# A change to a kernel

A Trainium2 kernel in raw Bass. Each change is traced through the code before it is run; then its result is given, and at the end why.

## The inputs

From the reference program:

~~~python
kernel_name = 'mk_seq_postln_d1_jaxref_r8_51db84'
~~~

The reference program's inputs, by name, type and shape:

~~~text
L0_attn_x: float32 [4, 1024, 128]
L0_attn_g_ln: float32 [128]
L0_attn_W_q: float32 [128, 128]
L0_attn_W_k: float32 [128, 128]
L0_attn_W_v: float32 [128, 256]
L0_attn_W_g: float32 [128, 256]
L0_attn_W_r: float32 [128, 128]
L0_attn_xl_u: float32 [128]
L0_attn_xl_v: float32 [128]
L0_attn_W_o: float32 [256, 128]
L0_ffn_wqkv: float32 [2, 128, 1536]
L0_ffn_q_scale: float32 [2, 64]
L0_ffn_k_scale: float32 [2, 64]
L0_ffn_wo: float32 [2, 512, 128]
L0_ffn_ln_g: float32 [2, 128]
L0_ffn_ln_b: float32 [2, 128]
L0_ffn_w1: float32 [2, 128, 682]
L0_ffn_b1: float32 [2, 682]
L0_ffn_w2: float32 [2, 341, 128]
L0_ffn_b2: float32 [2, 128]
~~~

## The kernel

This version passes the check below. Parts that the changes do not touch are left out, as marked.

~~~python
from contextlib import ExitStack
import numpy as np
import concourse.bass as bass
from concourse import mybir
F32 = mybir.dt.float32
F32R = mybir.dt.float32r
BF16 = mybir.dt.bfloat16
ALU = mybir.AluOpType
ACT = mybir.ActivationFunctionType
AX = mybir.AxisListType
P = 128
B, T, D = 4, 1024, 128
NT = T // P
CH = 512
NC = T // CH
TC = CH // P
V = 256
VC = V // P
L = 2
H, DH = 8, 64
HH = DH // 2
INNER = H * DH
W = 64
HID = int(D * 4 * 2 / 3)
HCH = [(0, 128), (128, 128), (256, HID - 256)]
FIRST = 1
TAU = float(np.float32(D) ** np.float32(0.5))
MASKED = -1e30
QUADS = [(i, q) for i in range(NT) for q in range((i + 4) // 4)]
LOOP_SEMAPHORES = (
# ... lines 31 to 45 left out
def constants():
# ... lines 47 to 64 left out
    ident = np.eye(P, dtype=f)
# ... lines 66 to 69 left out
    own, before = c <= wi, c >= wi
# ... lines 71 to 75 left out
    masks = np.stack([np.tile(a, (1, 4)) for a in masks], 1).astype(f)
    return {"c_rel": rel, "c_rot": np.ascontiguousarray(rot), "c_ident": ident, "c_centre": centre,
            "c_causal": causal, "c_masks": masks}
def build(nc, a, out):
    ctx = ExitStack()
    with ctx:
        def sem(name):
            return ctx.enter_context(nc.semaphore(name))
        loop_semaphores = {name: sem(name) for name in LOOP_SEMAPHORES}
        counted = loop_semaphores.get
        def sb(name, shape, dt=F32, stack=None):
            return (stack or ctx).enter_context(nc.sbuf_tensor(name, shape, dt))
        ps = ctx.enter_context(nc.psum_tensor("ps", [P, 8, CH], F32))
        XS = sb("XS", [P, 2 * B, T + 1])
        ident = sb("ident", [P, P])
# ... lines 91 to 93 left out
        mhalf = sb("mhalf", [P, 16])
# ... lines 95 to 105 left out
        tcos = sb("tcos", [P, L, NT, 2, DH])
        tsin = sb("tsin", [P, L, NT, 2, DH])
# ... lines 108 to 113 left out
        KEYF, QSIN, QCOS = rel[:, 0, :], rel[:, 1, :], rel[:, 2, :]
# ... lines 115 to 131 left out
        XR = sb("XR", [P, T], stack=sa)
        XT = sb("XT", [P, T], stack=sa)
        QA = sb("QA", [P, T], stack=sa)
        QB = sb("QB", [P, T], stack=sa)
# ... lines 136 to 143 left out
        UT = sb("UT", [P, NC, CH], stack=sa)
# ... lines 145 to 190 left out
            def _(sp):
                for dst, src in map_loads:
                    sp.dma_start(dst, src).then_inc(s_maps, 16)
                for s in loop_semaphores.values():
                    sp.sem_inc(s, FIRST)
            @block.scalar
            def _(act):
                act.dma_start(xin[:].unsqueeze(1), x_dram[:, 0:1]).then_inc(x_in, 16)
                for dst, src in first_loads:
                    act.dma_start(dst, src).then_inc(s_load, 16)
            @block.gpsimd
            def _(pool):
                nc.gpsimd.memset(XS[:, :, 0:1], 0.0).then_inc(s_init, 1)
                nc.gpsimd.memset(mhalf[:], -0.5).then_inc(s_init, 1)
                nc.gpsimd.memset(mean1[:], 1.0 / P).then_inc(s_init, 1)
                pool.wait_ge(s_init, 3)
# ... lines 207 to 215 left out
        SLOT = {4: (0, 1), 5: (2, 3), 6: (4, 5), 7: (6, 7)}
        NQ = len(QUADS)
# ... lines 218 to 225 left out
            def _(sp):
                for dst, src in later_loads:
                    sp.dma_start(dst, src).then_inc(s_load2, 16)
                def load_tokens(b):
                    sp.wait_ge(raw_t, FIRST + b)
                    sp.wait_ge(xn_r, FIRST + b)
                    sp.dma_start(xin[:].unsqueeze(1), x_dram[:, bass.ds(b, 1)]).then_inc(x_in, 16)
                load_tokens(1)
                sp.wait_ge(q_split, 1)
                sp.dma_start(wqkv[:], a["L0_ffn_wqkv"][1]).then_inc(s_rest, 16)
                with sp.Fori(2, B) as b:
                    load_tokens(b)
            @block.gpsimd
            def _(pool):
                def token_scale(b):
                    pool.wait_ge(ms_r, FIRST + 1 + b)
                    nc.gpsimd.tensor_tensor(xrs[:], xms[:, 1, :], mhalf[:, 0:NT], ALU.pow).then_inc(rx_r, 1)
                def position_queries(b):
                    pool.wait_ge(m_r, FIRST + 2 + b * 2)
                    nc.gpsimd.tensor_tensor(QB[:], m1[:], m2[:], ALU.add).then_inc(qb_r, 1)
                def rstd(c, b):
                    pool.wait_ge(var_r, FIRST + 1 + c + b * NC)
                    nc.gpsimd.tensor_tensor(yrs[:], yvar[:], mhalf[:, 0:TC], ALU.pow).then_inc(rstd_r, 1)
                def batch(b, more):
                    if more:
                        token_scale(b + 1)
                    rstd(0, b)
                    if more:
                        position_queries(b + 1)
                    rstd(1, b)
                def prepare(l):
                    for qk in range(2):
                        for tab, out_t in ((0, tcos), (1, tsin)):
                            nc.gpsimd.tensor_tensor(out_t[:, l, :, qk, :], rot[:, :, 2 * qk + tab, :],
                                                    qks[:, l, qk:qk + 1, :].to_broadcast([P, NT, DH]), ALU.mult)
                    nc.gpsimd.tensor_tensor(w1[:, l, :], w1[:, l, :], lnv[:, l, 0:1].to_broadcast([P, 2 * HID]),
                                            ALU.mult).then_inc(s_w1, 1)
                    pool.wait_ge(s_w1, l + 1)
                    parts = [(wqkv[:], wqkv_main[:, l, :], wqkv_rest[:, l, :]), (w1[:, l, :], w1_main[:, l, :], w1_rest[:, l, :]),
                             (w2[:, l, 0:2, :], w2_main[:, l, 0:2, :], w2_rest[:, l, 0:2, :])]
                    for n, (whole, main, rest) in enumerate(parts):
                        nc.gpsimd.tensor_copy(main, whole).then_inc(w_split, 1)
                        pool.wait_ge(w_split, len(parts) * l + n + 1)
                        nc.gpsimd.tensor_tensor(rest, whole, main.bitcast(F32), ALU.subtract).then_inc(q_split, 1)
                token_scale(0)
                position_queries(0)
                pool.wait_ge(s_load2, 16 * len(later_loads))
                pool.wait_ge(s_c1, 1)
                prepare(0)
                with pool.Fori(0, B - 1) as b:
                    batch(b, True)
                pool.wait_ge(s_rest, 16)
                prepare(1)
                batch(B - 1, False)
# ... lines 280 to 615 left out
        sf.__enter__()
        ffn(nc, sem, counted, lambda name, shape, dt=F32, stack=None: sb(name, shape, dt, stack or sf), ps, XS, ident, identb, centre, mean1, mhalf, masksb, wqkv_main, wqkv_rest, wo, w1_main, w1_rest, w2_main,
            w2_rest, c1, b2,
            tcos, tsin, x_r)
        sf.close()
        finish(nc, sem, counted, sb, ps, XS, ident, mhalf, out)
def ffn(nc, sem, counted, sb, ps, XS, ident, identb, centre, mean1, mhalf, masksb, wqkv_main, wqkv_rest, wo, w1_main, w1_rest, w2_main,
            w2_rest, c1, b2,
        tcos, tsin, x_r):
    X1 = sb("X1", [P, B, T + 1])
    VB = sb("VB", [P, 4, H, DH + 1])
    VA = sb("VA", [P, 4, H, DH + 1])
    qT = sb("qT", [P, H, P])
    kT = sb("kT", [P, 2, H // 2, 3, W])
    hid = sb("hid", [P, 3, CH])
    with ExitStack() as turn:
        hT = sb("hT", [P, CH], stack=turn)
        hT_main = sb("hT_main", [P, 2, CH], F32R, turn)
        hT_rest = sb("hT_rest", [P, 2, CH], F32R, turn)
# ... lines 635 to 648 left out
        h2 = sb("h2", [P, 2, CH], stack=turn)
# ... lines 650 to 659 left out
    ini = sem("ffn_buffers_set")
# ... lines 661 to 671 left out
        "hn_main_ready", "hn_rest_ready", "w1_done", "gelu_ready", "hidden_ready", "hidden_main_ready",
        "hidden_rest_ready", "w2_done"))
    BQ, BV, BT, BS, BP = 0, 2, 3, 5, 7
    def due(v):
        return not isinstance(v, int) or v > FIRST
    def tiles(t):
        return t // NT, t % NT
    def loops(eng, step, lead):
        for t in range(-lead, 0):
            step(0, t, NT)
        with eng.Fori(0, B - 1) as b:
            for t in range(NT):
                step(b, t, 2 * NT)
        for t in range(NT):
            step(B - 1, t, NT)
    for l in range(L):
        with nc.Block() as block:
            n0 = l * B * NT
            def cnt(b, t, per=1, k=0):
                return b * (NT * per) + (FIRST + (n0 + t) * per + k)
            def chunk(b, t, per=1, k=0):
                return b * (NC * per) + (FIRST + (l * B * NC + t // TC) * per + k)
            @block.gpsimd
            def _(pool):
                if l == 0:
                    nc.gpsimd.memset(VA[:, :, :, 0:DH], 0.0).then_inc(ini, 1)
                    nc.gpsimd.memset(VA[:, :, :, DH:DH + 1], 1.0).then_inc(ini, 1)
                    nc.gpsimd.memset(VB[:, :, :, DH:DH + 1], 1.0).then_inc(ini, 1)
                    nc.gpsimd.memset(kT[:], 0.0).then_inc(ini, 1)
                    nc.gpsimd.memset(qT[:], 0.0).then_inc(ini, 1)
                    nc.gpsimd.memset(X1[:, :, 0:1], 0.0).then_inc(ini, 1)
                    pool.wait_ge(ini, 6)
                def split(b, t):
                    c = t // TC % NC
                    pool.wait_ge(hm_r, chunk(b, t, 1, 1))
                    nc.gpsimd.tensor_tensor(hT_rest[:, c, :], hT[:], hT_main[:, c, :].bitcast(F32),
                                            ALU.subtract).then_inc(h_r, 1)
                def step(b, t, end):
                    if t == -4:
                        split(b, 0)
                    j = t + 5
                    if j % TC == 0 and j < end:
                        split(b, j)
                    j = t + 4
                    if j < end:
                        pool.wait_ge(rc_r, cnt(b, j, 1, 1))
                        pool.wait_ge(rs_r, cnt(b, j, 2, 2))
                        if due(cnt(b, j)):
                            pool.wait_ge(qkn_r, cnt(b, j))
                        nc.gpsimd.tensor_tensor(qkr[:], rc[:], rs[:], ALU.add).then_inc(add_r, 1)
                        pool.wait_ge(ssr, cnt(b, j, 1, 1))
                        nc.gpsimd.tensor_tensor(rn16[:, j % 2, :], ss16[:, j % 2, :], mhalf[:], ALU.pow).then_inc(rn_r, 1)
                loops(pool, step, 4)
            @block.scalar
            def _(act):
                if l == 0:
                    act.wait_ge(ini, 6)
                def shift(b, t):
                    db, tt = tiles(t)
                    c = tt // TC
                    g = b * NC + (FIRST + l * B * NC + db * NC + c)
                    act.wait_ge(x_r, g + 1)
                    if due(cnt(b, t - TC)):
                        act.wait_ge(qk_mm, cnt(b, t - TC))
                        act.wait_ge(v_mm, cnt(b, t - TC))
                    if due(chunk(b, t)):
                        act.wait_ge(h_r, chunk(b, t))
                    src = b + (l * B + db)
                    lo, up = (0, D // 2), (D // 2, D)
                    nc.scalar.activation(hT[lo[0]:lo[1]].unsqueeze(1),
                                         XS[lo[0]:lo[1], bass.ds(src, 1), 1 + c * CH:1 + (c + 1) * CH], ACT.Copy).then_inc(hs_r, 1)
                    nc.scalar.activation(hT[up[0]:up[1]].unsqueeze(1),
                                         XS[up[0]:up[1], bass.ds(src, 1), c * CH:(c + 1) * CH], ACT.Copy).then_inc(hs_r, 1)
                    act.wait_ge(hs_r, chunk(b, t, 2, 2))
                    nc.scalar.activation(hT_main[:, c, :], hT[:], ACT.Copy).then_inc(hm_r, 1)
# ... lines 747 to 750 left out
                def step(b, t, end):
                    if t == -4:
                        shift(b, 0)
                    j = t + 5
                    if j % TC == 0 and j < end:
                        shift(b, j)
                    j = t + 2
                    if 0 <= j < end:
                        qp = ps[:, BT, :].rearrange("p (h n) -> p h n", n=P)
                        kp = ps[:, BT + 1, :].rearrange("p (h s n) -> p h s n", s=2, n=W)
                        act.wait_ge(tq_mm, cnt(b, j, 1, 1))
                        nc.scalar.activation(qT[0:DH, 0:H:2, :], qp[0:DH], ACT.Copy).then_inc(qT_r, 1)
                        act.wait_ge(tk_mm, cnt(b, j, 1, 1))
                        nc.scalar.activation(kT[:, j % 2, :, 0:3:2, :], kp, ACT.Copy).then_inc(kT_r, 1)
                        nc.scalar.activation(qT[DH:P, 1:H:2, :], qp[DH:P], ACT.Copy).then_inc(qT_r, 1)
                    j = t + 1
                    if 0 <= j < end:
                        keep_pT(b, j, 0)
                    j = t + 2
                    if 0 <= j < end:
                        nc.scalar.activation(kT[:, (j + 1) % 2, :, 1:2, :], kp[:, :, 1:2, :], ACT.Copy).then_inc(kT_r, 1)
                    j = t + 3
                    if 0 <= j < end:
                        act.wait_ge(v_mm, cnt(b, j, 1, 1))
                        if due(cnt(b, j - 2, 2)):
                            act.wait_ge(pv_mm, cnt(b, j - 2, 2))
                        v = ps[:, BV, :].rearrange("p (h d) -> p h d", h=H)
                        nc.scalar.activation(VB[:, j % 4, :, 0:DH], v, ACT.Copy).then_inc(v_r, 1)
                        nc.scalar.activation(VA[0:W, j % 4, :, 0:DH], v[0:W], ACT.Copy).then_inc(v_r, 1)
                        nc.scalar.activation(VA[W:P, (j + 1) % 4, :, 0:DH], v[W:P], ACT.Copy).then_inc(v_r, 1)
                    j = t + 1
                    if 0 <= j < end:
                        keep_pT(b, j, 1)
                    j = t + 4
                    if j < end:
                        act.wait_ge(rc_r, cnt(b, j, 1, 1))
                        act.wait_ge(rs_r, cnt(b, j, 2, 2))
                        if due(cnt(b, j)):
                            act.wait_ge(ssr, cnt(b, j))
                        nc.scalar.activation(sq[:], ps[:, BQ:BQ + 2, :], ACT.Square).then_inc(sq_r, 1)
                    if t >= 0:
                        act.wait_ge(ot_mm, cnt(b, t, 1, 1))
                        nc.scalar.activation(oT[:], ps[:, BP, :].rearrange("p (m n) -> p m n", n=P), ACT.Copy).then_inc(ot_r, 1)
                    for f in range(2):
                        j = t + 2
                        if 0 <= j < end:
                            act.wait_ge(sub_r, cnt(b, j, 2, f + 1))
                            p = prb[:, j % 2, 4 * f:4 * f + 4, :]
                            nc.scalar.activation(p, p, ACT.Exp).then_inc(e_r, 1)
                loops(act, step, 4)
            @block.vector
            def _(dve):
                if l == 0:
                    dve.wait_ge(ini, 6)
                def largest_off(b, j, f):
                    dve.wait_ge(s_mm, cnt(b, j, 2, f + 1))
                    s = ps[:, BS + f, :].rearrange("p (h n) -> p h n", n=P)
                    m = mx[:, f, 0:4]
                    nc.vector.tensor_reduce(m, s, AX.X, ALU.max).then_inc(mx_r, 1)
                    dve.wait_ge(mx_r, cnt(b, j, 2, f + 1))
                    nc.vector.tensor_tensor(prb[:, j % 2, 4 * f:4 * f + 4, :], s,
                                            m.unsqueeze(2).to_broadcast([P, 4, P]), ALU.subtract).then_inc(sub_r, 1)
                def step(b, t, end):
                    j = t + 4
                    if j < end:
                        tt = j % NT
                        qk = ps[:, BQ:BQ + 2, :].rearrange("p a (h d) -> p a h d", h=H)
                        dve.wait_ge(qk_mm, cnt(b, j, 1, 1))
                        if due(cnt(b, j)):
                            dve.wait_ge(add_r, cnt(b, j))
                        nc.vector.tensor_tensor(rc[:].rearrange("p a (h d) -> p a h d", h=H), qk,
                                                tcos[:, l, tt].unsqueeze(2).to_broadcast([P, 2, H, DH]),
                                                ALU.mult).then_inc(rc_r, 1)
                        ro = rs[:].rearrange("p a (h d) -> p a h d", h=H)
                        for f in range(2):
                            i0, o0 = f * HH, (1 - f) * HH
                            nc.vector.tensor_tensor(
                                ro[:, :, :, o0:o0 + HH], qk[:, :, :, i0:i0 + HH],
                                tsin[:, l, tt, :, i0:i0 + HH].unsqueeze(2).to_broadcast([P, 2, H, HH]),
                                ALU.mult).then_inc(rs_r, 1)
                    j = t + 3
                    if 0 <= j < end:
                        dve.wait_ge(add_r, cnt(b, j, 1, 1))
                        dve.wait_ge(rn_r, cnt(b, j, 1, 1))
                        nc.vector.tensor_tensor(qkn[:, j % 2].rearrange("p a (h d) -> p (a h) d", h=H),
                                                qkr[:].rearrange("p a (h d) -> p (a h) d", h=H),
                                                rn16[:, j % 2, :].unsqueeze(2).to_broadcast([P, 16, DH]),
                                                ALU.mult).then_inc(qkn_r, 1)
                    j = t + 2
                    if 0 <= j < end:
                        largest_off(b, j, 0)
                    j = t + 2
                    if 0 <= j < end:
                        largest_off(b, j, 1)
                    j = t + 4
                    if j < end:
                        r = ss16[:, j % 2, :]
                        dve.wait_ge(sq_r, cnt(b, j, 1, 1))
                        nc.vector.tensor_reduce(r, sq[:].rearrange("p a (h d) -> p (a h) d", h=H), AX.X, ALU.add).then_inc(ss_own, 1)
                        dve.wait_ge(ss_own, cnt(b, j, 1, 1))
                        nc.vector.tensor_scalar(r, r, 1e-24, None, ALU.max).then_inc(ssr, 1)
                    j = t + 1
                    if 0 <= j < end:
                        for f in range(2):
                            dve.wait_ge(pv_mm, cnt(b, j, 2, f + 1))
                            o = ps[:, BT + f, 0:4 * (DH + 1)].rearrange("p (h d) -> p h d", h=4)
                            r = oinv[:, 4 * f:4 * f + 4]
                            nc.vector.reciprocal(r.unsqueeze(2), o[:, :, DH:DH + 1]).then_inc(oi_r, 1)
                            dve.wait_ge(oi_r, cnt(b, j, 2, f + 1))
                            nc.vector.tensor_tensor(on[:, f:H:2, :], o[:, :, 0:DH],
                                                    r.unsqueeze(2).to_broadcast([P, 4, DH]), ALU.mult).then_inc(on_r, 1)
                    if t >= 0:
                        dve.wait_ge(wo_mm, cnt(b, t, 1, 1))
                        nc.vector.tensor_tensor(X1[:, bass.ds(b, 1), 1 + t * P:1 + (t + 1) * P],
                                                ps[:, BV:BV + 1, 0:P],
                                                XS[:, bass.ds(b + l * B, 1), 1 + t * P:1 + (t + 1) * P],
                                                ALU.add).then_inc(x1_r, 1)
                loops(dve, step, 4)
            @block.tensor
            def _(pe):
                if l == 0:
                    pe.wait_ge(ini, 6)
                def project(j, bank, m):
                    at_h = (j % NT) // TC, slice(j % TC * P, (j % TC + 1) * P)
                    main, rest = hT_main[:, at_h[0], at_h[1]], hT_rest[:, at_h[0], at_h[1]]
                    w = slice(m * INNER, (m + 1) * INNER)
                    nc.tensor.matmul(ps[:, bank, :], rest, wqkv_main[:, l, w], start=True, stop=False)
                    nc.tensor.matmul(ps[:, bank, :], main, wqkv_rest[:, l, w], start=False, stop=False)
                    return nc.tensor.matmul(ps[:, bank, :], main, wqkv_main[:, l, w], start=False, stop=True)
                def step(b, t, end):
                    j = t + 4
                    if j < end:
# ... lines 883 to 970 left out
        with nc.Block() as block:
            g0 = l * B * NC
            BC, BW2 = 6, 7
            def at(b, c, per=1, k=0):
                return b * (NC * per) + (FIRST + (g0 + c) * per + k)
            def rounds(eng, step, lead):
                for c in range(-lead, 0):
                    step(0, c, NC)
                with eng.Fori(0, B - 1) as b:
                    for c in range(NC):
                        step(b, c, 2 * NC)
                for c in range(NC):
                    step(B - 1, c, NC)
            @block.gpsimd
            def _(pool):
                def step(b, c, end):
                    j = c + 2
                    if j < end:
                        pool.wait_ge(hv_r, at(b, j, 1, 1))
                        nc.gpsimd.tensor_tensor(hrs[:], hvar[:], mhalf[:, 0:TC], ALU.pow).then_inc(hr_r, 1)
                    j = c + 1
                    if 0 <= j < end:
                        for k in range(3):
                            pool.wait_ge(hidm_r, at(b, j, 3, k + 1))
                            nc.gpsimd.tensor_tensor(hid_rest[:, j % 2, k, :], hid[:, k, :],
                                                    hid_main[:, j % 2, k, :].bitcast(F32), ALU.subtract).then_inc(hidx_r, 1)
                rounds(pool, step, 2)
            @block.scalar
            def _(act):
                def gelu(b, j, k):
                    m = HCH[k][1]
                    act.wait_ge(w1_mm, at(b, j, 3, k + 1))
                    if due(at(b, j, 3, k - 2)):
                        act.wait_ge(hid_r, at(b, j, 3, k - 2))
                    nc.scalar.activation(gel[0:m, k, :], ps[0:m, 2 * k + 1, :], ACT.Gelu,
                                         bias=c1[0:m, l, 3 + k:4 + k]).then_inc(ge_r, 1)
                def main_of_hidden(b, j, k):
                    act.wait_ge(hid_r, at(b, j, 3, k + 1))
                    if due(at(b, j - 1)):
                        act.wait_ge(w2_mm, at(b, j - 1))
                    nc.scalar.activation(hid_main[:, j % 2, k, :], hid[:, k, :], ACT.Copy).then_inc(hidm_r, 1)
                def step(b, c, end):
                    ahead, mid = c + 2 < end, 0 <= c + 1 < end
                    if ahead:
                        j = c + 2
                        r = j % NC
                        x = bass.ds(b + j // NC, 1)
                        act.wait_ge(x1_r, b * NT + (FIRST + l * B * NT + (j + 1) * TC))
                        if due(at(b, j - 1)):
                            act.wait_ge(ce_mm, at(b, j - 1))
                        nc.scalar.activation(h2[0:D // 2, r:r + 1, :], X1[0:D // 2, x, 1 + r * CH:1 + (r + 1) * CH],
                                             ACT.Copy).then_inc(h2_r, 1)
                        nc.scalar.activation(h2[D // 2:D, r:r + 1, :], X1[D // 2:D, x, r * CH:(r + 1) * CH],
                                             ACT.Copy).then_inc(h2_r, 1)
                    if mid:
                        gelu(b, c + 1, 0)
                    if ahead:
                        act.wait_ge(ce_mm, at(b, j, 1, 1))
                        if due(at(b, j - 1)):
                            act.wait_ge(hn_r, at(b, j - 1))
                        nc.scalar.activation(hc[:, j % 2, :], ps[:, BC, :], ACT.Copy).then_inc(hc_r, 1)
                        nc.scalar.activation(hsq[:], ps[:, BC, :], ACT.Square).then_inc(hc_r, 1)
                    if mid:
                        main_of_hidden(b, c + 1, 0)
                        gelu(b, c + 1, 1)
                        main_of_hidden(b, c + 1, 1)
                        gelu(b, c + 1, 2)
                    if ahead:
                        act.wait_ge(hn_r, at(b, j, 1, 1))
                        nc.scalar.activation(hn_main[:, j % 2, :], hn[:], ACT.Copy).then_inc(hnm_r, 1)
                    if mid:
                        main_of_hidden(b, c + 1, 2)
                if l == 0:
                    act.wait_ge(hid_set, 1)
                rounds(act, step, 2)
            @block.vector
            def _(dve):
                def hidden(b, j, k):
                    m = HCH[k][1]
                    dve.wait_ge(ge_r, at(b, j, 3, k + 1))
                    if due(at(b, j, 3, k - 2)):
                        dve.wait_ge(hidx_r, at(b, j, 3, k - 2))
                    nc.vector.scalar_tensor_tensor(hid[0:m, k, :], ps[0:m, 2 * k, :], c1[0:m, l, k:k + 1],
                                                   gel[0:m, k, :], ALU.add, ALU.mult).then_inc(hid_r, 1)
                def step(b, c, end):
                    ahead, mid = c + 2 < end, 0 <= c + 1 < end
                    j = c + 2
                    if mid:
                        hidden(b, c + 1, 0)
                    if ahead:
                        dve.wait_ge(sv_mm, at(b, j, 1, 1))
                        nc.vector.tensor_scalar(hvar[:], ps[:, BC, 0:TC], 1e-5, None, ALU.add).then_inc(hv_r, 1)
                    if mid:
                        hidden(b, c + 1, 1)
                    if ahead:
                        dve.wait_ge(hb_mm, at(b, j, 1, 1))
                        dve.wait_ge(hc_r, at(b, j, 2, 1))
                        nc.vector.tensor_tensor(hn[:], ps[:, BC, :], hc[:, j % 2, :], ALU.mult).then_inc(hn_r, 1)
                    if mid:
                        hidden(b, c + 1, 2)
                    if ahead:
                        dve.wait_ge(hnm_r, at(b, j, 1, 1))
                        nc.vector.tensor_tensor(hn_rest[:, j % 2, :], hn[:], hn_main[:, j % 2, :].bitcast(F32),
                                                ALU.subtract).then_inc(hnx_r, 1)
                    if c >= 0:
                        dve.wait_ge(w2_mm, at(b, c, 1, 1))
                        nc.vector.scalar_tensor_tensor(
                            XS[:, bass.ds(b + B, 1), 1 + c * CH:1 + (c + 1) * CH], ps[:, BW2:BW2 + 1, :],
                            b2[:, l:l + 1], X1[:, bass.ds(b, 1), 1 + c * CH:1 + (c + 1) * CH],
                            ALU.add, ALU.add).then_inc(x_r, 1)
                if l == 0:
                    nc.vector.memset(hid[:, 2, :], 0.0).then_inc(hid_set, 1)
                    dve.wait_ge(hid_set, 1)
                rounds(dve, step, 2)
            @block.tensor
            def _(pe):
                def three(out, w_main, w_rest, x_main, x_rest, first=True, last=True):
                    nc.tensor.matmul(out, w_main, x_rest, start=first, stop=False)
                    nc.tensor.matmul(out, w_rest, x_main, start=False, stop=False)
                    return nc.tensor.matmul(out, w_main, x_main, start=False, stop=last)
                def project_in(b, j, k):
                    o, m = HCH[k]
                    if k == 0:
                        pe.wait_ge(hnx_r, at(b, j, 1, 1))
                    if due(at(b, j, 3, k - 2)):
                        pe.wait_ge(hid_r, at(b, j, 3, k - 2))
                    for half in range(2):
                        w = slice(half * HID + o, half * HID + o + m)
                        last = three(ps[0:m, 2 * k + half, :], w1_main[:, l, w], w1_rest[:, l, w],
                                     hn_main[:, j % 2, :], hn_rest[:, j % 2, :])
                    last.then_inc(w1_mm, 1)
                def step(b, c, end):
                    ahead, mid = c + 2 < end, 0 <= c + 1 < end
                    j = c + 2
                    if mid:
                        project_in(b, c + 1, 0)
                    if ahead:
                        pe.wait_ge(h2_r, at(b, j, 2, 2))
                        if due(at(b, j)):
                            pe.wait_ge(hn_r, at(b, j))
                        nc.tensor.matmul(ps[:, BC, :], centre[:], h2[:, j % NC, :], start=True, stop=True).then_inc(ce_mm, 1)
                    if mid:
                        project_in(b, c + 1, 1)
                    if ahead:
                        pe.wait_ge(hc_r, at(b, j, 2, 2))
                        for s in range(TC):
                            last = nc.tensor.matmul(ps[:, BC, s:s + 1], hsq[:, s * P:(s + 1) * P], mean1[:],
                                                    start=True, stop=True)
                        last.then_inc(sv_mm, 1)
                    if mid:
                        project_in(b, c + 1, 2)
                    if ahead:
                        pe.wait_ge(hr_r, at(b, j, 1, 1))
                        for s in range(TC):
                            last = nc.tensor.transpose(ps[:, BC, s * P:(s + 1) * P], hrs[:, s:s + 1].to_broadcast([P, P]), ident[:])
                        last.then_inc(hb_mm, 1)
                    if c >= 0:
                        pe.wait_ge(hidx_r, at(b, c, 3, 3))
                        if due(at(b, c) + B * NC):
                            pe.wait_ge(x_r, at(b, c) + B * NC)
                        for k, (o, m) in enumerate(HCH):
                            last = three(ps[:, BW2, :], w2_main[0:m, l, k, :], w2_rest[0:m, l, k, :],
                                         hid_main[0:m, c % 2, k, :], hid_rest[0:m, c % 2, k, :], k == 0, k == 2)
                        last.then_inc(w2_mm, 1)
                rounds(pe, step, 2)
def finish(nc, sem, counted, sb, ps, XS, ident, mhalf, out):
    NG = B * NC
    ys = sb("ys", [P, 2, CH])
    mu = sb("mu", [P, NG, TC])
    zc = sb("zc", [P, NG, TC, D])
    zs = sb("zs", [P, 2, TC, D])
    zv = sb("zv", [P, NG, TC])
    zr = sb("zr", [P, NG, TC])
    zo = sb("zo", [P, 2, TC, D])
    (s_y, s_t, s_m, s_m2, s_c, s_q, s_v, s_v2, s_r, s_o) = (counted(n) for n in (
        "sum_ready", "sum_transposed", "total_ready", "mean_ready", "centred_ready", "zsquares_ready", "zsum_ready",
        "zvar_ready", "zrstd_ready", "result_ready"))
    s_out = [sem(f"result_stored_{c}") for c in range(NC)]
    out_v = out.rearrange("b (t p) d -> p b t d", p=P)
    F2 = FIRST + 1
    with nc.Block() as block:
        @block.sync
        def _(sp):
            with sp.Fori(0, B) as b:
                for c in range(NC):
                    sp.wait_ge(s_o, F2 + c + b * NC)
                    sp.dma_start(out_v[:, bass.ds(b, 1), c * TC:(c + 1) * TC, :], zo[:, c:c + 1]).then_inc(s_out[c], 16)
            for c in range(NC):
                sp.wait_ge(s_out[c], 16 * B)
        @block.gpsimd
        def _(pool):
            def add(g):
                b, c = g // NC, g % NC
                if g >= 2:
                    pool.wait_ge(s_t, FIRST + g - 1)
                nc.gpsimd.tensor_tensor(ys[:, c:c + 1, :], XS[:, b:b + 1, 1 + c * CH:1 + (c + 1) * CH],
                                        XS[:, B + b:B + b + 1, 1 + c * CH:1 + (c + 1) * CH], ALU.add).then_inc(s_y, 1)
            def root(g, n):
                pool.wait_ge(s_v2, FIRST + g + n)
                nc.gpsimd.tensor_tensor(zr[:, g:g + n, :], zv[:, g:g + n, :],
                                        mhalf[:, 0:n * TC].rearrange("p (g t) -> p g t", g=n), ALU.pow).then_inc(s_r, 1)
            for g in range(NG):
                add(g)
                if g % 2 == 1 and g >= 3:
                    root(g - 3, 2)
            root(NG - 2, 2)
        @block.tensor
        def _(pe):
            for g in range(NG):
                c = g % 2
                pe.wait_ge(s_y, F2 + g)
                if g >= 2:
                    pe.wait_ge(s_c, FIRST + g - 1)
                for s in range(TC):
                    last = nc.tensor.transpose(ps[:, c, s * P:(s + 1) * P], ys[:, c, s * P:(s + 1) * P], ident[:])
                last.then_inc(s_t, 1)
        @block.scalar
        def _(act):
            for g in range(NG):
                act.wait_ge(s_c, F2 + g)
                if g >= 2:
                    act.wait_ge(s_v, FIRST + g - 1)
                nc.scalar.activation(zs[:, g % 2], zc[:, g], ACT.Square).then_inc(s_q, 1)
        @block.vector
        def _(dve):
            def centre_rows(g):
                z = ps[:, g % 2, :].rearrange("p (t d) -> p t d", d=D)
                dve.wait_ge(s_t, F2 + g)
                nc.vector.tensor_reduce(mu[:, g, :], z, AX.X, ALU.add).then_inc(s_m, 1)
                dve.wait_ge(s_m, F2 + g)
                nc.vector.tensor_scalar(mu[:, g, :], mu[:, g, :], 1.0 / D, None, ALU.mult).then_inc(s_m2, 1)
                dve.wait_ge(s_m2, F2 + g)
                nc.vector.tensor_tensor(zc[:, g], z, mu[:, g, :].unsqueeze(2).to_broadcast([P, TC, D]),
                                        ALU.subtract).then_inc(s_c, 1)
            def variance(g):
                dve.wait_ge(s_q, F2 + g)
                nc.vector.tensor_reduce(zv[:, g, :], zs[:, g % 2], AX.X, ALU.add).then_inc(s_v, 1)
                dve.wait_ge(s_v, F2 + g)
                nc.vector.tensor_scalar(zv[:, g, :], zv[:, g, :], 1.0 / D, 1e-5, ALU.mult, ALU.add).then_inc(s_v2, 1)
            def scale(g):
                dve.wait_ge(s_r, F2 + g // 2)
                if g >= 2:
                    dve.wait_ge(s_out[g % 2], 16 * (g // 2))
                nc.vector.tensor_tensor(zo[:, g % 2], zc[:, g], zr[:, g, :].unsqueeze(2).to_broadcast([P, TC, D]),
                                        ALU.mult).then_inc(s_o, 1)
            for g in range(NG + 4):
                if g < NG:
                    centre_rows(g)
                if 1 <= g <= NG:
                    variance(g - 1)
                if g >= 4:
                    scale(g - 4)
def kernel(**inputs):
    import numpy as _np
    import concourse.bacc as _bacc
# ... lines 1226 to 1229 left out
    for name, value in {**inputs, **constants()}.items():
        arr = _np.ascontiguousarray(value)
        arrays[f"in_{name}"] = arr
        aps[name] = nc.dram_tensor(f"in_{name}", arr.shape, _mybir.dt.from_np(arr.dtype), kind="ExternalInput").ap()
    out = nc.dram_tensor("out", (B, T, D), _mybir.dt.float32, kind="ExternalOutput").ap()
# ... lines 1235 to 1238 left out
~~~

## The check

Each version is built for the chip and then run in the instruction-level simulator with its race detector on. The run must end, and the outputs must be finite and agree with the reference within bounds. A version can fail by a data race, a semaphore race, a deadlock, NaN or inf, wrong values, a read of memory that it has not written, or a refusal by the build. The simulator fills memory that was never written with NaN and refuses most reads of bytes that still belong to an earlier tile.

## Change 1, to the kernel above

~~~diff
--- before.py
+++ after.py
@@ -616,12 +616,11 @@
         sf.__enter__()
         ffn(nc, sem, counted, lambda name, shape, dt=F32, stack=None: sb(name, shape, dt, stack or sf), ps, XS, ident, identb, centre, mean1, mhalf, masksb, wqkv_main, wqkv_rest, wo, w1_main, w1_rest, w2_main,
             w2_rest, c1, b2,
-            tcos, tsin, x_r)
+            tcos, tsin, x_r, out)
         sf.close()
-        finish(nc, sem, counted, sb, ps, XS, ident, mhalf, out)
 def ffn(nc, sem, counted, sb, ps, XS, ident, identb, centre, mean1, mhalf, masksb, wqkv_main, wqkv_rest, wo, w1_main, w1_rest, w2_main,
             w2_rest, c1, b2,
-        tcos, tsin, x_r):
+        tcos, tsin, x_r, out):
     X1 = sb("X1", [P, B, T + 1])
     VB = sb("VB", [P, 4, H, DH + 1])
     VA = sb("VA", [P, 4, H, DH + 1])
@@ -672,6 +671,67 @@
         "hn_main_ready", "hn_rest_ready", "w1_done", "gelu_ready", "hidden_ready", "hidden_main_ready",
         "hidden_rest_ready", "w2_done"))
     BQ, BV, BT, BS, BP = 0, 2, 3, 5, 7
+    flat = lambda buf: buf[:].rearrange("p a h d -> p (a h d)")
+    ys = flat(VA)[:, 0:CH]
+    zs = flat(VA)[:, CH:2 * CH].rearrange("p (t d) -> p t d", d=D)
+    zc = flat(VB)[:, 0:2 * CH].rearrange("p (c t d) -> p c t d", c=NC, d=D)
+    zo = flat(VB)[:, 2 * CH:4 * CH].rearrange("p (c t d) -> p c t d", c=NC, d=D)
+    mu = sb("mu", [P, NC, TC])
+    zv = sb("zv", [P, NC, TC])
+    zr = sb("zr", [P, NC, TC])
+    (s_y, s_t, s_m, s_m2, s_c, s_q, s_v, s_v2, s_r, s_o) = (counted(n) for n in (
+        "sum_ready", "sum_transposed", "total_ready", "mean_ready", "centred_ready", "zsquares_ready", "zsum_ready",
+        "zvar_ready", "zrstd_ready", "result_ready"))
+    s_out = [sem(f"result_stored_{c}") for c in range(NC)]
+    out_v = out.rearrange("b (t p) d -> p b t d", p=P)
+    BZ = 7
+    def zn(b, c, k=0):
+        return b * NC + (FIRST + c + k)
+    def add_input(pool, b, c):
+        pool.wait_ge(x_r, b * NC + (FIRST + L * B * NC + c + 1))
+        if due(zn(b, c)):
+            pool.wait_ge(s_t, zn(b, c))
+        nc.gpsimd.tensor_tensor(ys.unsqueeze(1), XS[:, bass.ds(b, 1), 1 + c * CH:1 + (c + 1) * CH],
+                                XS[:, bass.ds(b + B, 1), 1 + c * CH:1 + (c + 1) * CH], ALU.add).then_inc(s_y, 1)
+    def transpose_sum(pe, b, c):
+        pe.wait_ge(s_y, zn(b, c, 1))
+        if due(zn(b, c)):
+            pe.wait_ge(s_c, zn(b, c))
+        for t in range(TC):
+            last = nc.tensor.transpose(ps[:, BZ, t * P:(t + 1) * P], ys[:, t * P:(t + 1) * P], ident[:])
+        last.then_inc(s_t, 1)
+    def centre_sum(dve, b, c):
+        z = ps[:, BZ, :].rearrange("p (t d) -> p t d", d=D)
+        dve.wait_ge(s_t, zn(b, c, 1))
+        nc.vector.tensor_reduce(mu[:, c, :], z, AX.X, ALU.add).then_inc(s_m, 1)
+        dve.wait_ge(s_m, zn(b, c, 1))
+        nc.vector.tensor_scalar(mu[:, c, :], mu[:, c, :], 1.0 / D, None, ALU.mult).then_inc(s_m2, 1)
+        dve.wait_ge(s_m2, zn(b, c, 1))
+        nc.vector.tensor_tensor(zc[:, c], z, mu[:, c, :].unsqueeze(2).to_broadcast([P, TC, D]),
+                                ALU.subtract).then_inc(s_c, 1)
+    def square_sum(act, b, c):
+        act.wait_ge(s_c, zn(b, c, 1))
+        if due(zn(b, c)):
+            act.wait_ge(s_v, zn(b, c))
+        nc.scalar.activation(zs, zc[:, c], ACT.Square).then_inc(s_q, 1)
+    def sum_variance(dve, b, c):
+        dve.wait_ge(s_q, zn(b, c, 1))
+        nc.vector.tensor_reduce(zv[:, c, :], zs, AX.X, ALU.add).then_inc(s_v, 1)
+        dve.wait_ge(s_v, zn(b, c, 1))
+        nc.vector.tensor_scalar(zv[:, c, :], zv[:, c, :], 1.0 / D, 1e-5, ALU.mult, ALU.add).then_inc(s_v2, 1)
+    def sum_rstd(pool, b, c):
+        pool.wait_ge(s_v2, zn(b, c, 1))
+        nc.gpsimd.tensor_tensor(zr[:, c, :], zv[:, c, :], mhalf[:, 0:TC], ALU.pow).then_inc(s_r, 1)
+    def scale_sum(dve, b, c):
+        dve.wait_ge(s_r, zn(b, c, 1))
+        if not isinstance(b, int) or b:
+            dve.wait_ge(s_out[c], b * 16)
+        nc.vector.tensor_tensor(zo[:, c], zc[:, c], zr[:, c, :].unsqueeze(2).to_broadcast([P, TC, D]),
+                                ALU.mult).then_inc(s_o, 1)
+    def store_sums(sp, b):
+        for c in range(NC):
+            sp.wait_ge(s_o, zn(b, c, 1))
+            sp.dma_start(out_v[:, bass.ds(b, 1), c * TC:(c + 1) * TC, :], zo[:, c:c + 1]).then_inc(s_out[c], 16)
     def due(v):
         return not isinstance(v, int) or v > FIRST
     def tiles(t):
@@ -693,14 +753,6 @@
                 return b * (NC * per) + (FIRST + (l * B * NC + t // TC) * per + k)
             @block.gpsimd
             def _(pool):
-                if l == 0:
-                    nc.gpsimd.memset(VA[:, :, :, 0:DH], 0.0).then_inc(ini, 1)
-                    nc.gpsimd.memset(VA[:, :, :, DH:DH + 1], 1.0).then_inc(ini, 1)
-                    nc.gpsimd.memset(VB[:, :, :, DH:DH + 1], 1.0).then_inc(ini, 1)
-                    nc.gpsimd.memset(kT[:], 0.0).then_inc(ini, 1)
-                    nc.gpsimd.memset(qT[:], 0.0).then_inc(ini, 1)
-                    nc.gpsimd.memset(X1[:, :, 0:1], 0.0).then_inc(ini, 1)
-                    pool.wait_ge(ini, 6)
                 def split(b, t):
                     c = t // TC % NC
                     pool.wait_ge(hm_r, chunk(b, t, 1, 1))
@@ -724,8 +776,6 @@
                 loops(pool, step, 4)
             @block.scalar
             def _(act):
-                if l == 0:
-                    act.wait_ge(ini, 6)
                 def shift(b, t):
                     db, tt = tiles(t)
                     c = tt // TC
@@ -751,6 +801,7 @@
                 def step(b, t, end):
                     if t == -4:
                         shift(b, 0)
+                        act.wait_ge(ini, 6)
                     j = t + 5
                     if j % TC == 0 and j < end:
                         shift(b, j)
@@ -801,7 +852,12 @@
             @block.vector
             def _(dve):
                 if l == 0:
-                    dve.wait_ge(ini, 6)
+                    nc.vector.memset(qT[:], 0.0).then_inc(ini, 1)
+                    nc.vector.memset(kT[:], 0.0).then_inc(ini, 1)
+                    nc.vector.memset(VA[:, :, :, 0:DH], 0.0).then_inc(ini, 1)
+                    nc.vector.memset(VA[:, :, :, DH:DH + 1], 1.0).then_inc(ini, 1)
+                    nc.vector.memset(VB[:, :, :, DH:DH + 1], 1.0).then_inc(ini, 1)
+                    nc.vector.memset(X1[:, :, 0:1], 0.0).then_inc(ini, 1)
                 def largest_off(b, j, f):
                     dve.wait_ge(s_mm, cnt(b, j, 2, f + 1))
                     s = ps[:, BS + f, :].rearrange("p (h n) -> p h n", n=P)
@@ -868,8 +924,6 @@
                 loops(dve, step, 4)
             @block.tensor
             def _(pe):
-                if l == 0:
-                    pe.wait_ge(ini, 6)
                 def project(j, bank, m):
                     at_h = (j % NT) // TC, slice(j % TC * P, (j % TC + 1) * P)
                     main, rest = hT_main[:, at_h[0], at_h[1]], hT_rest[:, at_h[0], at_h[1]]
@@ -976,14 +1030,30 @@
             def rounds(eng, step, lead):
                 for c in range(-lead, 0):
                     step(0, c, NC)
-                with eng.Fori(0, B - 1) as b:
+                if l < L - 1:
+                    with eng.Fori(0, B - 1) as b:
+                        for c in range(NC):
+                            step(b, c, 2 * NC)
                     for c in range(NC):
-                        step(b, c, 2 * NC)
-                for c in range(NC):
-                    step(B - 1, c, NC)
+                        step(B - 1, c, NC)
+                else:
+                    for c in range(NC):
+                        step(0, c, 2 * NC)
+                    with eng.Fori(0, B - 2) as done:
+                        for c in range(NC):
+                            step(done + 1, c, 2 * NC, done)
+                    for c in range(NC):
+                        step(B - 1, c, NC, B - 2)
+            if l == L - 1:
+                @block.sync
+                def _(sp):
+                    with sp.Fori(0, B - 1) as b:
+                        store_sums(sp, b)
             @block.gpsimd
             def _(pool):
-                def step(b, c, end):
+                def step(b, c, end, done=None):
+                    if done is not None:
+                        add_input(pool, done, c)
                     j = c + 2
                     if j < end:
                         pool.wait_ge(hv_r, at(b, j, 1, 1))
@@ -994,6 +1064,8 @@
                             pool.wait_ge(hidm_r, at(b, j, 3, k + 1))
                             nc.gpsimd.tensor_tensor(hid_rest[:, j % 2, k, :], hid[:, k, :],
                                                     hid_main[:, j % 2, k, :].bitcast(F32), ALU.subtract).then_inc(hidx_r, 1)
+                    if done is not None:
+                        sum_rstd(pool, done, c)
                 rounds(pool, step, 2)
             @block.scalar
             def _(act):
@@ -1009,7 +1081,7 @@
                     if due(at(b, j - 1)):
                         act.wait_ge(w2_mm, at(b, j - 1))
                     nc.scalar.activation(hid_main[:, j % 2, k, :], hid[:, k, :], ACT.Copy).then_inc(hidm_r, 1)
-                def step(b, c, end):
+                def step(b, c, end, done=None):
                     ahead, mid = c + 2 < end, 0 <= c + 1 < end
                     if ahead:
                         j = c + 2
@@ -1032,6 +1104,9 @@
                         nc.scalar.activation(hsq[:], ps[:, BC, :], ACT.Square).then_inc(hc_r, 1)
                     if mid:
                         main_of_hidden(b, c + 1, 0)
+                    if done is not None:
+                        square_sum(act, done, c)
+                    if mid:
                         gelu(b, c + 1, 1)
                         main_of_hidden(b, c + 1, 1)
                         gelu(b, c + 1, 2)
@@ -1052,16 +1127,20 @@
                         dve.wait_ge(hidx_r, at(b, j, 3, k - 2))
                     nc.vector.scalar_tensor_tensor(hid[0:m, k, :], ps[0:m, 2 * k, :], c1[0:m, l, k:k + 1],
                                                    gel[0:m, k, :], ALU.add, ALU.mult).then_inc(hid_r, 1)
-                def step(b, c, end):
+                def step(b, c, end, done=None):
                     ahead, mid = c + 2 < end, 0 <= c + 1 < end
                     j = c + 2
                     if mid:
                         hidden(b, c + 1, 0)
+                    if done is not None:
+                        centre_sum(dve, done, c)
                     if ahead:
                         dve.wait_ge(sv_mm, at(b, j, 1, 1))
                         nc.vector.tensor_scalar(hvar[:], ps[:, BC, 0:TC], 1e-5, None, ALU.add).then_inc(hv_r, 1)
                     if mid:
                         hidden(b, c + 1, 1)
+                    if done is not None:
+                        sum_variance(dve, done, c)
                     if ahead:
                         dve.wait_ge(hb_mm, at(b, j, 1, 1))
                         dve.wait_ge(hc_r, at(b, j, 2, 1))
@@ -1078,6 +1157,8 @@
                             XS[:, bass.ds(b + B, 1), 1 + c * CH:1 + (c + 1) * CH], ps[:, BW2:BW2 + 1, :],
                             b2[:, l:l + 1], X1[:, bass.ds(b, 1), 1 + c * CH:1 + (c + 1) * CH],
                             ALU.add, ALU.add).then_inc(x_r, 1)
+                    if done is not None:
+                        scale_sum(dve, done, c)
                 if l == 0:
                     nc.vector.memset(hid[:, 2, :], 0.0).then_inc(hid_set, 1)
                     dve.wait_ge(hid_set, 1)
@@ -1099,11 +1180,14 @@
                         last = three(ps[0:m, 2 * k + half, :], w1_main[:, l, w], w1_rest[:, l, w],
                                      hn_main[:, j % 2, :], hn_rest[:, j % 2, :])
                     last.then_inc(w1_mm, 1)
-                def step(b, c, end):
+                def step(b, c, end, done=None):
                     ahead, mid = c + 2 < end, 0 <= c + 1 < end
                     j = c + 2
                     if mid:
                         project_in(b, c + 1, 0)
+                    if done is not None:
+                        pe.wait_ge(x_r, at(b, c) + B * NC)
+                        transpose_sum(pe, done, c)
                     if ahead:
                         pe.wait_ge(h2_r, at(b, j, 2, 2))
                         if due(at(b, j)):
@@ -1126,100 +1210,44 @@
                         last.then_inc(hb_mm, 1)
                     if c >= 0:
                         pe.wait_ge(hidx_r, at(b, c, 3, 3))
-                        if due(at(b, c) + B * NC):
+                        if done is not None:
+                            pe.wait_ge(s_c, zn(done, c, 1))
+                        elif due(at(b, c) + B * NC):
                             pe.wait_ge(x_r, at(b, c) + B * NC)
                         for k, (o, m) in enumerate(HCH):
                             last = three(ps[:, BW2, :], w2_main[0:m, l, k, :], w2_rest[0:m, l, k, :],
                                          hid_main[0:m, c % 2, k, :], hid_rest[0:m, c % 2, k, :], k == 0, k == 2)
                         last.then_inc(w2_mm, 1)
                 rounds(pe, step, 2)
-def finish(nc, sem, counted, sb, ps, XS, ident, mhalf, out):
-    NG = B * NC
-    ys = sb("ys", [P, 2, CH])
-    mu = sb("mu", [P, NG, TC])
-    zc = sb("zc", [P, NG, TC, D])
-    zs = sb("zs", [P, 2, TC, D])
-    zv = sb("zv", [P, NG, TC])
-    zr = sb("zr", [P, NG, TC])
-    zo = sb("zo", [P, 2, TC, D])
-    (s_y, s_t, s_m, s_m2, s_c, s_q, s_v, s_v2, s_r, s_o) = (counted(n) for n in (
-        "sum_ready", "sum_transposed", "total_ready", "mean_ready", "centred_ready", "zsquares_ready", "zsum_ready",
-        "zvar_ready", "zrstd_ready", "result_ready"))
-    s_out = [sem(f"result_stored_{c}") for c in range(NC)]
-    out_v = out.rearrange("b (t p) d -> p b t d", p=P)
-    F2 = FIRST + 1
     with nc.Block() as block:
+        b = B - 1
         @block.sync
         def _(sp):
-            with sp.Fori(0, B) as b:
-                for c in range(NC):
-                    sp.wait_ge(s_o, F2 + c + b * NC)
-                    sp.dma_start(out_v[:, bass.ds(b, 1), c * TC:(c + 1) * TC, :], zo[:, c:c + 1]).then_inc(s_out[c], 16)
+            store_sums(sp, b)
             for c in range(NC):
                 sp.wait_ge(s_out[c], 16 * B)
         @block.gpsimd
         def _(pool):
-            def add(g):
-                b, c = g // NC, g % NC
-                if g >= 2:
-                    pool.wait_ge(s_t, FIRST + g - 1)
-                nc.gpsimd.tensor_tensor(ys[:, c:c + 1, :], XS[:, b:b + 1, 1 + c * CH:1 + (c + 1) * CH],
-                                        XS[:, B + b:B + b + 1, 1 + c * CH:1 + (c + 1) * CH], ALU.add).then_inc(s_y, 1)
-            def root(g, n):
-                pool.wait_ge(s_v2, FIRST + g + n)
-                nc.gpsimd.tensor_tensor(zr[:, g:g + n, :], zv[:, g:g + n, :],
-                                        mhalf[:, 0:n * TC].rearrange("p (g t) -> p g t", g=n), ALU.pow).then_inc(s_r, 1)
-            for g in range(NG):
-                add(g)
-                if g % 2 == 1 and g >= 3:
-                    root(g - 3, 2)
-            root(NG - 2, 2)
+            for c in range(NC):
+                add_input(pool, b, c)
+            for c in range(NC):
+                sum_rstd(pool, b, c)
+        @block.scalar
+        def _(act):
+            for c in range(NC):
+                square_sum(act, b, c)
+        @block.vector
+        def _(dve):
+            for c in range(NC):
+                centre_sum(dve, b, c)
+            for c in range(NC):
+                sum_variance(dve, b, c)
+            for c in range(NC):
+                scale_sum(dve, b, c)
         @block.tensor
         def _(pe):
-            for g in range(NG):
-                c = g % 2
-                pe.wait_ge(s_y, F2 + g)
-                if g >= 2:
-                    pe.wait_ge(s_c, FIRST + g - 1)
-                for s in range(TC):
-                    last = nc.tensor.transpose(ps[:, c, s * P:(s + 1) * P], ys[:, c, s * P:(s + 1) * P], ident[:])
-                last.then_inc(s_t, 1)
-        @block.scalar
-        def _(act):
-            for g in range(NG):
-                act.wait_ge(s_c, F2 + g)
-                if g >= 2:
-                    act.wait_ge(s_v, FIRST + g - 1)
-                nc.scalar.activation(zs[:, g % 2], zc[:, g], ACT.Square).then_inc(s_q, 1)
-        @block.vector
-        def _(dve):
-            def centre_rows(g):
-                z = ps[:, g % 2, :].rearrange("p (t d) -> p t d", d=D)
-                dve.wait_ge(s_t, F2 + g)
-                nc.vector.tensor_reduce(mu[:, g, :], z, AX.X, ALU.add).then_inc(s_m, 1)
-                dve.wait_ge(s_m, F2 + g)
-                nc.vector.tensor_scalar(mu[:, g, :], mu[:, g, :], 1.0 / D, None, ALU.mult).then_inc(s_m2, 1)
-                dve.wait_ge(s_m2, F2 + g)
-                nc.vector.tensor_tensor(zc[:, g], z, mu[:, g, :].unsqueeze(2).to_broadcast([P, TC, D]),
-                                        ALU.subtract).then_inc(s_c, 1)
-            def variance(g):
-                dve.wait_ge(s_q, F2 + g)
-                nc.vector.tensor_reduce(zv[:, g, :], zs[:, g % 2], AX.X, ALU.add).then_inc(s_v, 1)
-                dve.wait_ge(s_v, F2 + g)
-                nc.vector.tensor_scalar(zv[:, g, :], zv[:, g, :], 1.0 / D, 1e-5, ALU.mult, ALU.add).then_inc(s_v2, 1)
-            def scale(g):
-                dve.wait_ge(s_r, F2 + g // 2)
-                if g >= 2:
-                    dve.wait_ge(s_out[g % 2], 16 * (g // 2))
-                nc.vector.tensor_tensor(zo[:, g % 2], zc[:, g], zr[:, g, :].unsqueeze(2).to_broadcast([P, TC, D]),
-                                        ALU.mult).then_inc(s_o, 1)
-            for g in range(NG + 4):
-                if g < NG:
-                    centre_rows(g)
-                if 1 <= g <= NG:
-                    variance(g - 1)
-                if g >= 4:
-                    scale(g - 4)
+            for c in range(NC):
+                transpose_sum(pe, b, c)
 def kernel(**inputs):
     import numpy as _np
     import concourse.bacc as _bacc
~~~

### Trace

1. The hunks, in diff order.
- The calls pass `out` into `ffn`; `finish` is removed.
- `ffn` gains views `ys`, `zs` over `VA` and `zc`, `zo` over `VB`, new buffers `mu`, `zv`, `zr` of `[P, NC, TC]`, the ten sum semaphores, `s_out`, bank `BZ = 7`, and helper functions.
- The six memsets move from the gpsimd to the vector queue. The `ini` waits on gpsimd, vector and tensor go; the scalar wait moves after `shift(b, 0)`.
- `rounds` splits for `l == L - 1`. A sync store loop appears, and each engine's `step` gains `done` with the layer norm of an earlier batch.
- PE waits on `x_r` before `transpose_sum` and on `s_c` before the W2 group.
- A last block handles batch 3.

2. Views. `VA` and `VB` each hold 4*8*65 = 2080 floats per partition. `ys` takes 0..511 and `zs` 512..1023. `zc` takes 0..1023 and `zo` 1024..2047. None overlap and all are in bounds. The views are first used in the second layer's FFN block, after the attention block that reads `VA` and `VB` has ended. No attention follows.

3. Initialisation. Does a consumer overtake the memsets? ACT's `shift` touches only `XS`, `hT` and `hT_main`. ACT then passes `act.wait_ge(ini, 6)` before its first write to `qT`, `kT`, `VB` or `VA`. PE's reads of those buffers lie in omitted lines; the available signals `qT_r`, `kT_r` and `v_r` all come from ACT after that wait. Pool's printed attention work touches none of these buffers. `X1[:, :, 0:1]` is read by ACT only in the next block. Six increments still match the count 6. No fault shows.

4. Trip counts with B = 4, NC = 2. For the last layer, leads c = -2, -1 run, then b = 0 without `done`. The `Fori(0, 2)` gives done 0, 1 with b = 1, 2, and the tail has b = 3, done = 2. The sync loop stores b = 0, 1, 2 and the last block stores b = 3. Each `s_out[c]` reaches 64 = 16*B. Every batch is normalised once.

5. Semaphore values. `zn(0, 0, 1)` is 2, the value of `s_y` after its first increment from 1. For done = 1, c = 0 it is 4; for b = 3, c = 1 it is 9, the eighth increment. `add_input(0, 0)` waits for `x_r` >= 1+16+1 = 18. Starting at 1, there are 8 increments before the FFN loops, 8 from layer 0 and one from this chunk, giving 18. These agree.

6. Bank 7. At b = 1, c = 0, PE waits for `x_r` >= 1+8+2+8 = 19: the two b = 0 chunks have been evacuated. The transposes then overwrite the bank, DVE reads it, and `s_c` >= 2 is required before W2 starts. The bank is free at both handovers.

7. Could the added waits form a cycle? Pool makes `ys`, PE transposes after `project_in(..., 0)`, and DVE centres after `hidden(..., 0)`. ACT squares after `main_of_hidden(..., 0)`, whose `hid_r` came from that `hidden`. ACT then issues gelu 1, DVE runs `hidden` 1 and `sum_variance`, and Pool's `sum_rstd` follows its three hidden rests. `scale_sum` is the last DVE work of the trip. Each wait has a producer placed earlier. The final block runs the same chain; ACT's second square waits for `s_v` from the first `sum_variance`, which DVE reaches after both centre steps. No cycle appears.

8. Buffer reuse. A second `ys` write waits for `s_t`, and a second `zs` write for `s_v`. `zc[:, c]` is rewritten on DVE after its `scale_sum`. Its ACT read finished through `s_q`, needed by `sum_variance`. `zo[:, c]` waits for 16*b on its own semaphore, so no two stores in flight share a count. The Pool `tensor_tensor` operands are all in SBUF, and DVE's PSUM reads have one PSUM tensor input each.

9. Who owns the bytes of `mu`, `zv` and `zr`? The lambda puts them on `sf`. They are entered at function indentation, after `with ExitStack() as turn:` has closed. `hT`, `hT_main` and `hT_rest` are on `turn`. So is `h2`, printed as `h2 = sb("h2", [P, 2, CH], stack=turn)` within a `with` that has also ended before `ini = sem(...)`. The handles stay in use afterwards, although their space is already released. This is how the attention and FFN buffers take turns on the same bytes, kept apart by block boundaries. `hid`, whose zeros must survive the next attention, is kept outside.

10. Is that released space where `mu` lands? In the passing kernel the printed code makes no SBUF allocation inside `ffn` after the close of the second `turn`; `finish` allocates only after `ffn` has returned and `sf` has closed. The new allocations are therefore the first to receive the space freed by the second `turn` while its handles are live. Each takes NC*TC = 8 floats, 32 bytes. With the stack-like reuse on which the turns depend, they fall at the bottom of the region after `hid`. The FFN buffers named in the printed code besides `h2` are `hsq`, `hc`, `hn`, `hn_main`, `hn_rest`, `hvar`, `hrs`, `gel`, `hid_main` and `hid_rest`: ten names for the ten omitted lines after `h2`. This makes `h2` the likely first of that group, with the three new buffers over `h2[:, 0, 0:24]`. The exact address rests partly on omitted lines, but some live FFN buffer at the bottom is hit in any case.

11. Does anything order those accesses? Take b = 1, c = 0, done = 0, so j = 2 and r = 0. ACT writes `h2[:, 0]` after `ce_mm` for j = 1. DVE writes `mu[:, 0, :]` after `s_t` >= 2. PE issues the transposes, then waits on `h2_r` and reads `h2[:, 0, :]` in the centre matmul. DVE's `mu` write waits for neither `h2_r` nor this `ce_mm`, and neither ACT's copy nor PE's matmul waits for `s_m`. The Trainium skill's overview says engines run independently and synchronise only through semaphores, so both pairs are unordered. Later `zv` (DVE) and `zr` (Pool) writes meet the same bytes. Corrupted `h2` columns would also give wrong values, but that is the consequence.

12. Forecast. The views, counts, bank 7 and the new waits hold. The fault met first is the unordered access between `mu`, `zv`, `zr` and a live `turn` buffer, most likely `h2`, in the first trip with `done`. The race detector should report it before output values are compared. The remaining doubt is the allocator's placement.

Verdict before the run: it fails with a data race (chance of passing: 10 in 100).

### Result

The version read memory that it had not written, or went out of bounds.

~~~text
RuntimeError: Attempt to read data for sbuf tensor h2 (id: 87) accessed memory that's potentially conflicting with
  - mu (line 87, 
~~~

## Trying a fix

Steps 9 and 10 found this fault: `h2` (id 87) is the tensor read and `mu` (line 87) a conflicting owner; the message is cut after that. `zv` and `zr` share the slip. The unused tail of `VA` supplies 24 floats without any allocation.

~~~diff
--- before.py
+++ after.py
@@ -677,7 +677,6 @@
     zc = flat(VB)[:, 0:2 * CH].rearrange("p (c t d) -> p c t d", c=NC, d=D)
     zo = flat(VB)[:, 2 * CH:4 * CH].rearrange("p (c t d) -> p c t d", c=NC, d=D)
-    mu = sb("mu", [P, NC, TC])
-    zv = sb("zv", [P, NC, TC])
-    zr = sb("zr", [P, NC, TC])
+    mu, zv, zr = (flat(VA)[:, 2 * CH + n * NC * TC:2 * CH + (n + 1) * NC * TC].rearrange("p (c t) -> p c t", c=NC)
+                  for n in range(3))
     (s_y, s_t, s_m, s_m2, s_c, s_q, s_v, s_v2, s_r, s_o) = (counted(n) for n in (
         "sum_ready", "sum_transposed", "total_ready", "mean_ready", "centred_ready", "zsquares_ready", "zsum_ready",
~~~

The three views take floats 1024 to 1047 of 2080 in `VA`, beside `ys` and `zs`, so no live FFN buffer loses bytes and SBUF use does not grow. Attention has ended before their first use. Their accesses keep the waits on `s_m`, `s_m2`, `s_v2` and `s_r`. The remaining risk is a fault that the first one hid: a count built from `done + 1`, or an unseen use of `VA`. The printed chains show neither. Chance of passing: 83 in 100.

The patched version passed the check.

The patched version passed, so with `mu`, `zv` and `zr` as views over `VA` no read is refused; it was not run on a chip. The patch cures the fault: the three take floats 1024 to 1047, which neither `ys` nor `zs` holds, and no wait changes. It gives up no overlap and no part of the change, but ties three more buffers to the end of the attention's use of `VA`. The three views were not tested singly.

## Why change 1 failed

A buffer entered on a stack loses its bytes when that stack closes, and the next allocation may receive them, however long the old handle stays in use. The rule comes from the message together with the `turn` code. Before the change, the printed code made no SBUF allocation between that close and the last use of the FFN buffers.

A chip would be exposed as well (not run): the Trainium skill's architecture page says engines run independently unless a semaphore joins them, so `mu` could overwrite `h2` columns before PE's centre matmul reads them, depending on timing.

The trace in hindsight. Steps 9 to 11 reached the cause and even the pair `mu` and `h2`. Step 12 went wrong: "The race detector should report it before output values are compared." It compared the race only with wrong values and never with the memory ownership check. The check's own text says that the simulator "refuses most reads of bytes that still belong to an earlier tile". A handle used after its space went to another name comes close to that wording, so a refused read deserved to be weighed against a data race.

Step 11 has two wrong details. For j = 2 ACT waits for `ce_mm` >= `at(b, 1)`, which counts the centre matmul of j = 0, not of j = 1. And "both pairs are unordered" holds only for PE's matmul: ACT issues its `h2` copies before `gelu(b, c + 1, 0)`, and DVE's `hidden(b, c + 1, 0)` waits for that gelu on `ge_r` before `centre_sum` writes `mu`, so ACT's copy comes before that write.

The counts recompute correctly: `x_r` 18 and 19, `s_y` 2, 4 and 9, and 64 on each `s_out`. The views, the moved memsets and the new waits, which steps 2 to 8 found sound, stand unchanged in the patched version, which passed.

To carry over. When a change adds an allocation, check whether it stands after the close of a stack whose buffers are still used. If it does, and block boundaries do not keep the uses apart, weigh a refused read through the old handle as well as a race.
